# Splitting the gpsimd engine's wait for the second layer's row indices into one wait per half of the index table

A Trainium2 kernel in raw Bass, reviewed for correctness before it was run.

## The reference

~~~python
import numpy as np
import jax
import jax.numpy as jnp
def _softmax(x, axis=-1):
    return jax.nn.softmax(x, axis=axis)
def _gelu(x):
    return jax.nn.gelu(x, approximate=True)
def _silu(x):
    return jax.nn.silu(x)
def _sigmoid(x):
    return jax.nn.sigmoid(x)
def _layernorm(x, axis=-1, eps=1e-05):
    m = jnp.mean(x, axis=axis, keepdims=True)
    v = jnp.var(x, axis=axis, keepdims=True)
    return (x - m) / jnp.sqrt(v + eps)
def _scatter_add(tgt, idx, src, axis=0):
    return tgt.at[idx].add(src)
def _segment_sum(src, seg, n):
    return jax.ops.segment_sum(src, seg, n)
kernel_name = 'mk_gnn_preln_d2_gnn_r8_1e8d78'
def setup_inputs(seed: int=0):
    np.random.seed(seed)
    _w = jnp.asarray
    def _rec_inputs():
        import jax
        import jax.numpy as jnp
        _gk = jax.random.key(seed)
        x = -0.0001126 + 1 * jax.random.normal(jax.random.fold_in(_gk, 1), (3750, 256), jnp.float32)
        src = jax.random.randint(jax.random.fold_in(_gk, 2), (120000,), 0, 3750, jnp.int32)
        dst = jnp.minimum((3750 * jax.random.uniform(jax.random.fold_in(_gk, 3), (120000,)) ** 2.0).astype(jnp.int32), 29999)
        _o = jnp.argsort(dst, stable=True)
        src = src[_o]
        dst = dst[_o]
        edge_type_8 = jax.random.randint(jax.random.fold_in(_gk, 12), (120000,), 0, 8, jnp.int32)
        return (x, src, dst, edge_type_8)
    x, src, dst, edge_type_8 = _rec_inputs()
    def _L0_gnn_setup():
        import jax, jax.numpy as jnp
        import numpy as np
        N_NODES = 3750
        N_EDGES = 60000
        IN_FEAT = 256
        OUT_FEAT = 256
        N_RELS = 8
        N_HEADS = 4
        HEAD_DIM = OUT_FEAT // N_HEADS
        LEAKY_SLOPE = 0.2
        key = jax.random.key(seed)
        ks = jax.random.split(key, 8)
        inputs = jax.random.normal(ks[0], (N_NODES, IN_FEAT), dtype=jnp.float32)
        conv_weights = jax.random.normal(ks[1], (N_RELS, N_HEADS, IN_FEAT, HEAD_DIM), dtype=jnp.float32) * (1.0 / np.sqrt(IN_FEAT))
        attn_l = jax.random.normal(ks[2], (N_RELS, N_HEADS, HEAD_DIM), dtype=jnp.float32) * 0.1
        attn_r = jax.random.normal(ks[3], (N_RELS, N_HEADS, HEAD_DIM), dtype=jnp.float32) * 0.1
        h_bias = jax.random.normal(ks[4], (OUT_FEAT,), dtype=jnp.float32) * 0.02
        edge_src = jax.random.randint(ks[5], (N_EDGES,), 0, N_NODES, dtype=jnp.int32)
        edge_dst = jax.random.randint(ks[6], (N_EDGES,), 0, N_NODES, dtype=jnp.int32)
        edge_type = jax.random.randint(ks[7], (N_EDGES,), 0, N_RELS, dtype=jnp.int32)
        return {'inputs': inputs, 'conv_weights': conv_weights, 'attn_l': attn_l, 'attn_r': attn_r, 'h_bias': h_bias, 'edge_src': edge_src, 'edge_dst': edge_dst, 'edge_type': edge_type}
    _L0_gnn_all = _L0_gnn_setup()
    _L0_gnn_in = {k: v for k, v in _L0_gnn_all.items() if k in ('conv_weights', 'attn_l', 'attn_r', 'h_bias')}
    del _L0_gnn_all
    def _L1_gnn_setup():
        import jax, jax.numpy as jnp
        import numpy as np
        N_NODES = 2500
        N_EDGES = 80000
        D = 256
        N_RELS = 8
        N_BASES = 4
        LN_EPS = 1e-05
        key = jax.random.key(seed)
        ks = jax.random.split(key, 8)
        node_feats = jax.random.normal(ks[0], (N_NODES, D), dtype=jnp.float32)
        src = jax.random.randint(ks[1], (N_EDGES,), 0, N_NODES, dtype=jnp.int32)
        dst = jax.random.randint(ks[2], (N_EDGES,), 0, N_NODES, dtype=jnp.int32)
        edge_types = jax.random.randint(ks[3], (N_EDGES,), 0, N_RELS, dtype=jnp.int32)
        basis = jax.random.normal(ks[4], (N_BASES, D, D), dtype=jnp.float32) * (1.0 / np.sqrt(D))
        comp = jax.random.normal(ks[5], (N_RELS, N_BASES), dtype=jnp.float32) * (1.0 / np.sqrt(N_BASES))
        loop_w = jax.random.normal(ks[6], (D, D), dtype=jnp.float32) * (1.0 / np.sqrt(D))
        h_bias = jnp.zeros((D,), dtype=jnp.float32)
        ln_gamma = jnp.ones((D,), dtype=jnp.float32)
        ln_beta = jnp.zeros((D,), dtype=jnp.float32)
        return {'node_feats': node_feats, 'src': src, 'dst': dst, 'edge_types': edge_types, 'basis': basis, 'comp': comp, 'loop_w': loop_w, 'h_bias': h_bias, 'ln_gamma': ln_gamma, 'ln_beta': ln_beta}
    _L1_gnn_all = _L1_gnn_setup()
    _L1_gnn_in = {k: v for k, v in _L1_gnn_all.items() if k in ('basis', 'comp', 'loop_w', 'h_bias', 'ln_gamma', 'ln_beta')}
    del _L1_gnn_all
    return {'x': x, 'src': src, 'dst': dst, 'edge_type_8': edge_type_8, 'L0_gnn_conv_weights': _L0_gnn_in['conv_weights'], 'L0_gnn_attn_l': _L0_gnn_in['attn_l'], 'L0_gnn_attn_r': _L0_gnn_in['attn_r'], 'L0_gnn_h_bias': _L0_gnn_in['h_bias'], 'L1_gnn_basis': _L1_gnn_in['basis'], 'L1_gnn_comp': _L1_gnn_in['comp'], 'L1_gnn_loop_w': _L1_gnn_in['loop_w'], 'L1_gnn_h_bias': _L1_gnn_in['h_bias'], 'L1_gnn_ln_gamma': _L1_gnn_in['ln_gamma'], 'L1_gnn_ln_beta': _L1_gnn_in['ln_beta']}
def reference(x, src, dst, edge_type_8, L0_gnn_conv_weights, L0_gnn_attn_l, L0_gnn_attn_r, L0_gnn_h_bias, L1_gnn_basis, L1_gnn_comp, L1_gnn_loop_w, L1_gnn_h_bias, L1_gnn_ln_gamma, L1_gnn_ln_beta):
    import jax
    import jax.numpy as jnp
    def _L0_gnn_ref(inputs, conv_weights, attn_l, attn_r, h_bias, edge_src, edge_dst, edge_type):
        import jax, jax.numpy as jnp
        import numpy as np
        N_NODES = 3750
        N_EDGES = 60000
        IN_FEAT = 256
        OUT_FEAT = 256
        N_RELS = 8
        N_HEADS = 4
        HEAD_DIM = OUT_FEAT // N_HEADS
        LEAKY_SLOPE = 0.2
        feat_all = jnp.einsum('ni,rhid->rnhd', inputs, conv_weights)
        feat_src_e = feat_all[edge_type, edge_src]
        feat_dst_e = feat_all[edge_type, edge_dst]
        el = jnp.sum(feat_src_e * attn_l[edge_type], axis=-1)
        er = jnp.sum(feat_dst_e * attn_r[edge_type], axis=-1)
        e = jax.nn.leaky_relu(el + er, negative_slope=LEAKY_SLOPE)
        m = jax.ops.segment_max(e, edge_dst, num_segments=N_NODES)
        ex = jnp.exp(e - m[edge_dst])
        denom = jax.ops.segment_sum(ex, edge_dst, num_segments=N_NODES)
        alpha = ex / denom[edge_dst]
        h = jax.ops.segment_sum(alpha[..., None] * feat_src_e, edge_dst, num_segments=N_NODES)
        h = h.reshape(N_NODES, OUT_FEAT) + h_bias
        return h
    def _L1_gnn_ref(node_feats, src, dst, edge_types, basis, comp, loop_w, h_bias, ln_gamma, ln_beta):
        import jax, jax.numpy as jnp
        import numpy as np
        N_NODES = 2500
        N_EDGES = 80000
        D = 256
        N_RELS = 8
        N_BASES = 4
        LN_EPS = 1e-05
        W = jnp.einsum('rb,bio->rio', comp, basis)
        h_all = jnp.einsum('ni,rio->nro', node_feats, W)
        msgs = h_all[src, edge_types]
        agg = jax.ops.segment_sum(msgs, dst, num_segments=node_feats.shape[0])
        rgcn_out = agg + node_feats @ loop_w + h_bias
        h = jax.nn.gelu(rgcn_out + node_feats, approximate=False)
        mu = jnp.mean(h, axis=-1, keepdims=True)
        var = jnp.mean(jnp.square(h - mu), axis=-1, keepdims=True)
        return (h - mu) * jax.lax.rsqrt(var + LN_EPS) * ln_gamma + ln_beta
    h = jnp.maximum(_layernorm(x, axis=-1), 0.0)
    x = x + _L0_gnn_ref(h, L0_gnn_conv_weights, L0_gnn_attn_l, L0_gnn_attn_r, L0_gnn_h_bias, src, dst, edge_type_8)
    h = jnp.maximum(_layernorm(x, axis=-1), 0.0)
    x = x + _L1_gnn_ref(h, src, dst, edge_type_8, L1_gnn_basis, L1_gnn_comp, L1_gnn_loop_w, L1_gnn_h_bias, L1_gnn_ln_gamma, L1_gnn_ln_beta)
    return x
_drawn_inputs = setup_inputs
def setup_inputs(seed=0):
    import zlib
    import numpy as np
    out = dict(_drawn_inputs(seed))
    spreads = {'L1_gnn_h_bias': (0.0, 0.455), 'L1_gnn_ln_gamma': (1.0, 0.2), 'L1_gnn_ln_beta': (0.0, 0.1)}
    factors = {'L0_gnn_h_bias': 2.68}
    for name, (base, spread) in spreads.items():
        noise = np.random.default_rng([zlib.crc32(name.encode()), seed]).standard_normal(out[name].shape)
        drawn = base * np.exp(spread * noise) if base else spread * noise
        out[name] = jnp.asarray(drawn.astype(out[name].dtype))
    for name, factor in factors.items():
        out[name] = (out[name] * factor).astype(out[name].dtype)
    return out
~~~

## The kernel before

This version passed the check below.

Parts that the change does not touch are left out, as marked.

~~~python
from contextlib import ExitStack
import concourse.bass as bass
import numpy as np
from concourse import mybir
N, E, D, NREL, NH, HD = 3750, 120000, 256, 8, 4, 64
NB = 30
TAIL = N - (NB - 1) * 128
PAIRS = (E + NB * 255) // 256
CH = 2 * PAIRS
G = 32
KT = -(-CH // 128)
PAD = KT * 128 - CH
GROUPS = [(PAD, G - PAD)] + [(k, G) for k in range(G, KT * 128, G)]
LEAD = 256
TWOS = -(-E // 256)
NUNIT = TWOS + NB - 1
RING = 40
PLACES = 12
TOLD = 4
SETS = -(-NUNIT // 8)
BY_ACT = G - 8
GROUPS1 = [(k, min(16, NUNIT - k)) for k in range(0, NUNIT, 16)]
BEGINS = [b * E // (NB - 1) // 256 for b in range(NB - 1)] + [TWOS - 1]
ENDS = [(3 * i, 3 * i + 3, 3 * i + 4, 3 * i + 5, 3 * i + 6) for i in range(8)] + [
    (24, 26, 27, 28, 29), (26, 27, 29, 29, None), (27, NB, 31, None, None)]
ER, EC = 125, 960
PARTS = (slice(0, 112), slice(112, ER))
EP = LEAD + E + 128
ROW0 = D + NH
WIDE = NREL * (ROW0 + NH)
CW = 424
FAR = 1048576.0
NEG = -1e30
CUT = 1e31
BIG = float(2.0**100)
F32, I32, BF16, FR = mybir.dt.float32, mybir.dt.int32, mybir.dt.bfloat16, mybir.dt.float32r
UPPER = -4096
ND = 5
CUTS = 15
SIGNS = 21
TURN = 25
EASED = 15
ALU = mybir.AluOpType
ACT = mybir.ActivationFunctionType
AX = mybir.AxisListType.X
VE, SE, SYE, TE = mybir.EngineType.DVE, mybir.EngineType.Activation, mybir.EngineType.SP, mybir.EngineType.PE
def program(nc, x, src, dst, et, w0, al, ar, hb0, basis, comp, loopw, hb1, gam, bet, out):
    tab0 = nc.dram_tensor("tab0", [NB * 128 * NREL, ROW0], F32).ap()
    tab1 = nc.dram_tensor("tab1", [NB * 128 * NREL, D], F32).ap()
    w1d = nc.dram_tensor("w1d", [128, 2, 2048], F32).ap()
    xn = nc.dram_tensor("xn", [NB, 128, D], F32).ap()
    tab1p = tab1.rearrange("(q r) f -> q (r f)", r=NREL)
    sdst = nc.dram_tensor("sdst", [EP, 1], F32).ap()
    skey = nc.dram_tensor("skey", [EP, 1], F32).ap()
    okey = nc.dram_tensor("okey", [E], F32).ap()
    place = nc.dram_tensor("place", [N, 1], F32).ap()
    dlt = nc.dram_tensor("dlt", [KT * 128, 128], BF16).ap()
    typ = nc.dram_tensor("typ", [KT * 128, 128], BF16).ap()
    qd = nc.dram_tensor("qd", [KT * 128, 127], F32).ap()
    maskd = nc.dram_tensor("maskd", [6, KT, 4, 4, G], F32).ap()
    rtot = nc.dram_tensor("rtot", [ER], F32).ap()
    ctx = ExitStack()
    with ctx:
        def sb(name, shape, dt=F32):
            return ctx.enter_context(nc.sbuf_tensor(name, shape, dt))
        def sem(name):
            return ctx.enter_context(nc.semaphore(name))
        def over(name, shape, dt, at):
            return nc.alloc_sbuf_tensor_at(name, shape, dt, offset=at)[tuple(slice(None) for _ in shape)]
        X = sb("X", [128, NB, D])
        acc_at = nc.sbuf_base
        x_at = acc_at - 4 * NB * D
        ACC = sb("ACC", [128, NB * ROW0])
        z_at = nc.sbuf_base
        Z = sb("Z", [128, 2 * G * ROW0])
        FE = Z.rearrange("p (s k f) -> p s k f", s=2, f=ROW0)
        STF = Z[:, 0:2 * NREL * ROW0].rearrange("p (s n) -> p s n", s=2)
        ST = Z[:, 0:2 * NREL * ROW0].rearrange("p (s r f) -> p s r f", s=2, f=ROW0)
        z0 = 2 * NREL * ROW0
        W0 = Z[:, z0:z0 + 4096].rearrange("p (c n) -> p c n", c=2)
        BAS = Z[:, z0 + 4096:z0 + 6144].rearrange("p (c b o) -> p c b o", c=2, b=4)
        PRD = Z[:, z0 + 6144:z0 + 8192]
        oh_at = nc.sbuf_base
        OHZ = sb("OHZ", [128, 2 * G * 128])
        OH = OHZ.rearrange("p (s k d) -> p s k d", s=2, d=128)
        ERB = ACC[:, 6656:6656 + NB * 32]
        DLB = OHZ[:, G * 128:].bitcast(BF16).rearrange("p (s k e) -> p s k e", s=2, e=128)
        ALR = (OHZ[:, 4800:6848], Z[:, z0 + 4096:z0 + 6144])
        DN, SN, TN, KN, JN = (OHZ[0:ER, EC * i:EC * (i + 1)] for i in range(5))
        TK = OHZ[:, 4800:5824].rearrange("p (t e) -> p t e", e=128)
        TL = OHZ[:, 5824:6848].rearrange("p (t e) -> p t e", e=128)
        H = OHZ[:, 6848:7360].rearrange("p (s f) -> p s f", s=2)
        MR = OHZ[0:48, 7360:7872].rearrange("p (g h k) -> p g h k", g=4, h=4)
# ... lines 94 to 96 left out
        DL = sb("DL", [128, KT * 128], BF16)
        KI = sb("KI", [128, KT * 128], I32)
        td_at = nc.sbuf_base
        TD = sb("TD", [128, KT, 128])
        TY = TD[:, :, :].rearrange("p t e -> p (t e)").bitcast(BF16).rearrange("p (s c) -> p s c", s=2)
        iob = sb("iob", [128, 128])
        IDX = sb("IDX", [128, 130])
# ... lines 104 to 112 left out
        WH = over("wh0", [128, 2, WIDE], FR, acc_at)
        WX = over("wx0", [128, 2, WIDE], FR, z_at + 4 * z0 + 32768)
        HX = over("hx0", [128, 2, 2, 256], FR, acc_at + 8 * WIDE)
        W1 = over("w1", [128, 2, 2048], F32, x_at)
        ST1 = over("st1", [128, 4, 512], F32, x_at + 16384)
        XB = over("xb", [128, 2, D], F32, x_at + 24576)
        HT = over("ht", [128, 2, 128], F32, x_at + 26624)
        LWS = over("lws", [128, 2, D], F32, x_at + 27648)
        HB0 = over("hb0s", [128, D], F32, x_at + 29696)
        HB1 = over("hb1s", [1, D], F32, wex_at)
        HXA = over("hxa", [128, 2, ND, 256], FR, dl_at)
        ELB = sb("ELB", [128, ND, 32])
        MT = ACC[:, 5632:7680]
# ... lines 126 to 157 left out
        ERM = sb("ERM", [128, 1024])
        TLB = ERM[:, 0:512].bitcast(BF16).rearrange("p (t e) -> p t e", e=128)
        TYB = ERM[:, 512:1024].bitcast(BF16).rearrange("p (t e) -> p t e", e=128)
        ERG = sb("ERG", [128, G // 2, 96], BF16)
        TI = OHZ[:, 1920:2944].bitcast(I32).rearrange("p (t e) -> p t e", e=128)
# ... lines 163 to 176 left out
        SEL = OHZ[:, 0:2048].rearrange("p (a t c) -> p a t c", a=2, t=KT)
        TDF = TD[:, :, :].rearrange("p t e -> p (t e)")
# ... lines 179 to 182 left out
        EV = sb("EV", [128, G * 4])
        E2 = sb("E2", [128, G * 4])
        QQ = sb("QQ", [128, 129])
        FBW = sb("FBW", [128, 2, 128])
        FW, BW = FBW[:, 0, :], FBW[:, 1, :]
        MXZ = sb("MXZ", [128, 2, 128])
        MX, ZR = MXZ[:, 0, :], MXZ[:, 1, :]
        EX = sb("EX", [128, 128])
        HTL = HT, FBW, MXZ
        PK = sb("PK", [128, 2])
        RV = sb("RV", [1, 2, 128])
        MK = sb("MK", [1, 6, 128])
        MA = sb("MA", [128, 6, KT])
        MB = sb("MB", [128, 4, KT])
        MC = sb("MC", [128, 2, KT])
        sf = sb("sf", [1, 128])
        tb = sb("tb", [1, 128])
        CF = sb("CF", [1, 2, 128])
        CC = sb("CC", [128, 2])
# ... lines 202 to 213 left out
        PB = [ctx.enter_context(nc.psum_tensor(f"PB{i}", [128, 512], F32)) for i in range(8)]
# ... lines 215 to 314 left out
        s_sr, s_pair, s_add, s_acc, s_o1, s_ge, s_pl = (
            sem(f"s_{n}") for n in ("sr", "pair", "add", "acc", "o1", "ge", "pl"))
        s_sg, s_ki = sem("s_sg"), sem("s_ki")
        o_dve, o_act, o_pool = (sem(f"o_{n}") for n in ("dve", "act", "pool"))
        d_x = [sem(f"d_x{i}") for i in range(6)]
# ... lines 320 to 345 left out
        NG = len(GROUPS)
        full = (NB - 1) * 128
        XS = ((0, 2), (2, 6), (6, 14), (14, 22), (22, NB - 1))
        NORMS = [(0, 2), (2, 3), (3, 6)] + [(a, a + 3) for a in range(6, NB, 3)]
        NPAIR = CH // 2
        FIN = len(NORMS) + 1
        VISITS = KT // 2
# ... lines 353 to 407 left out
        LATE = finished_in(NG - 1)
# ... lines 409 to 533 left out
            sp.wait_ge(s_m, 2)
            sp.dma_start(qd.rearrange("(t p) e -> p t e", p=128), TK[:, :, 0:127]).then_inc(d_qd, 16)
            sp.wait_ge(s_mr, 1)
            sp.dma_start(maskd.rearrange("i t g h k -> (i t) (g h k)"), OHZ[0:48, 7360:7872]).then_inc(d_mk, 16)
            def load_targets(g):
                k0, n = GROUPS[g]
                sp.dma_start(DLB[:, g % 2, 0:n, :].rearrange("p k e -> p (k e)"),
                             dlt[k0:k0 + n, :].rearrange("(o k) e -> o (k e)", o=1).to_broadcast([128, n * 128])
                             ).then_inc(d_dlb[g % 2], 16)
            def load_types(g):
                k0, n = GROUPS[g]
                a = -(-n // 8)
                sp.dma_start(TY[0:32 * a, g % 2, 0:128 * n // a],
                             typ[k0:k0 + n, :].rearrange("(a k) e -> a (k e)", a=a).unsqueeze(1).to_broadcast([a, 32, 128 * n // a])
                             ).then_inc(d_ty[g % 2], 16)
            def load_masks(g):
                k0, n = GROUPS[g]
                w = 4 // mask_loads(g)
                for h in range(0, 4, w):
                    sp.dma_start(MK[:, :, n * h:n * h + n * w],
                                 maskd[:, k0 // 128, k0 % 128 // G, h:h + w, k0 % G:k0 % G + n].rearrange("(o i) h k -> o i (h k)", o=1)).then_inc(d_gm, 16)
            def load_steps(g):
                k0, n = GROUPS[g]
                sp.dma_start(QQ[0:4 * n, 1:128],
                             qd[k0:k0 + n, :].unsqueeze(0).to_broadcast([4, n, 127])).then_inc(d_gq, 16)
            sp.wait_ge(d_dlt, 16)
            sp.wait_ge(s_er, 1)
            load_targets(0)
            sp.wait_ge(d_typ, 16)
            load_types(0)
            sp.wait_ge(d_mk, 16)
            load_masks(0)
            sp.wait_ge(d_qd, 16)
            load_steps(0)
            load_targets(1)
            load_types(1)
            def load_block(r):
                if r > 1:
                    sp.wait_ge(s_h, NB + r - 1)
                    sp.wait_ge(d_xn[r % 2], 16 * (r // 2))
                t = block_rows(sp, SYE, r, x)
                sp.dma_start(XB[0:t.shape[0], r % 2, :], t).then_inc(d_xb[r % 2], 16)
            def store_block(r):
                sp.wait_ge(s_xn, r + 1)
                sp.dma_start(xn[r], XB[:, r % 2, :]).then_inc(d_xn[r % 2], 16)
            def store_table(r):
                t = block_rows(sp, SYE, r, tab1p)
                for j in range(4):
                    sp.wait_ge(s_ev, moved(r, j))
                    sp.dma_start(t[:, 512 * j:512 * j + 512], ST1[:, j, :]).then_inc(d_st[j], 16)
            sp.wait_ge(s_mm, 5 * NB)
            sp.wait_ge(s_ev, 3 * NB)
            sp.wait_ge(d_el, 16 * ND)
            sp.wait_ge(d_w1, 32)
            for i in range(2):
                sp.wait_ge(d_tab[i], 16 * (NB // 2 + 2 * i))
            sp.wait_ge(s_h, NB)
            sp.dma_start(W1[:, :, :], w1d).then_inc(d_wj, 16)
            sp.dma_start(LWS[:, :, :], loopw.rearrange("(c p) o -> p c o", p=128)).then_inc(d_wj, 16)
            sp.dma_start(HB1[:, :], hb1.rearrange("(o n) -> o n", o=1)).then_inc(d_wj, 16)
            sp.dma_start(HB0[:, :], hb0.rearrange("(o n) -> o n", o=1).to_broadcast([128, D])).then_inc(d_hb, 16)
            sp.wait_ge(s_prm, 1)
            load_block(0)
            load_block(1)
            for g in range(NG):
                if g + 1 < NG:
                    sp.wait_ge(s_z, g + 1)
                    load_masks(g + 1)
                    sp.wait_ge(s_mx, g + 1)
                    load_steps(g + 1)
                if g + 2 < NG:
                    sp.wait_ge(s_sc, all_scored(g))
                    load_targets(g + 2)
                    sp.wait_ge(s_ty, all_scored(g))
                    load_types(g + 2)
                r = finished_in(g)
                if 0 <= r < LATE:
                    store_block(r)
                    load_block(r + 2)
                    store_table(r)
            sp.wait_ge(s_fx, NG)
            for i, t in ((2, gam), (3, bet)):
                sp.dma_start(rows[:, i, :], t.rearrange("(o n) -> o n", o=1).to_broadcast([128, D])).then_inc(d_rows, 16)
            store_block(LATE)
            load_block(LATE + 2)
            store_block(LATE + 1)
            store_table(LATE)
            store_block(LATE + 2)
            store_table(LATE + 1)
            store_table(LATE + 2)
            for i in range(2):
                sp.wait_ge(d_xn[i], 16 * NB // 2)
            for j in range(4):
                sp.wait_ge(d_st[j], 16 * NB)
            sp.wait_ge(s_own, NB)
            for b in range(0, NB, 5):
                sp.dma_start(X[:, b:b + 5, :], xn[b:b + 5].rearrange("b p f -> p b f")).then_inc(d_back, 16)
            for b in range(NB):
                t = block_rows(sp, SYE, b, out)
                sp.wait_ge(s_pl, b + 1)
                sp.dma_start(t, X[0:t.shape[0], b, :]).then_inc(d_out, 16)
            sp.wait_ge(d_out, NB * 16)
        @block.gpsimd
        def _(pool):
            o = Order(o_pool)
            pool.memset(IDX[:, :], 0.0).then_inc(*o.of())
            pool.memset(MX[:, :], 0.0).then_inc(*o.of())
            pool.memset(ZR[:, :], 0.0).then_inc(*o.of())
            pool.memset(ones[:, :], 1.0).then_inc(*o.of())
            pool.memset(zer[:, :], 0.0).then_inc(*o.of())
            pool.memset(QQ[:, :], 0.0).then_inc(*o.of())
            pool.memset(sp4[:, :], 0.0).then_inc(*o.of())
            pool.memset(cnp[:, :], 0.0).then_inc(*o.of())
            pool.iota(iob[:, :], [[1, 128]], base=0, channel_multiplier=0,
                      allow_small_or_imprecise_dtypes=True).then_inc(*o.of())
            pool.iota(io30[:, :], [[1, NB]], base=0, channel_multiplier=0,
                      allow_small_or_imprecise_dtypes=True).then_inc(*o.of())
            pool.iota(key16[:, :], [[32, 4], [1, 4]], base=0, channel_multiplier=0,
                      allow_small_or_imprecise_dtypes=True).then_inc(*o.of())
            pool.iota(kid[:, :], [[128, KT]], base=0, channel_multiplier=1,
                      allow_small_or_imprecise_dtypes=True).then_inc(*o.of())
            pool.wait_ge(*o.last())
            pool.affine_select(out=ident[:, :], in_=ident[:, :], compare_op=ALU.not_equal, fill=1.0,
                               base=0, pattern=[[-1, 128]], channel_multiplier=1).then_inc(*o.of(s_const))
            pool.affine_select(out=MX[:, :], in_=MX[:, :], compare_op=ALU.not_equal, fill=1.0,
                               base=-127, pattern=[[-1, 128]], channel_multiplier=1).then_inc(*o.of())
            pool.affine_select(out=ZR[:, :], in_=ZR[:, :], compare_op=ALU.not_equal, fill=1.0,
                               base=127, pattern=[[-1, 128]], channel_multiplier=1).then_inc(*o.of(s_const))
            for j in range(4):
                pool.wait_ge(d_w[j], 16)
            pool.dma_start(cmp_[:, :], comp.rearrange("(o r) b -> o (r b)", o=1).to_broadcast([128, 32])).then_inc(d_m, 16)
            pool.wait_ge(s_zero, 2)
            pool.dma_start(nxi[0:ER - 1, :], dst[EC:E].rearrange("(p c) -> p c", c=EC)[:, 0:1]).then_inc(d_e[2], 16)
            pool.wait_ge(s_wx, 8)
            for c in range(2):
                pool.wait_ge(d_a[c], 16)
            for i in range(8):
                a, c, u = i // 4, i // 2 % 2, i % 2
                n = slice(1024 * u, 1024 * u + 1024)
                if i > 1:
                    pool.wait_ge(s_fr, i - 1)
                pool.tensor_tensor(PRD[:, n], W0[:, c, n], ALR[a][:, n], ALU.mult).then_inc(*o.of(s_fm))
            pool.wait_ge(d_b, 32)
            pool.wait_ge(d_m, 16)
            pool.wait_ge(s_wh, 8)
            pool.wait_ge(s_fr, 8)
            def relation_weights(c, relations):
                for r in relations:
                    w = (PRD, W0[:, 0, :])[c][:, 256 * r:256 * r + 256]
                    pool.tensor_scalar(w, BAS[:, c, 0, :], cmp_[:, 4 * r:4 * r + 1], None, ALU.mult).then_inc(*o.of())
                    for b in range(1, 4):
                        pool.wait_ge(*o.last())
                        pool.tensor_scalar(MT[:, 512:768], BAS[:, c, b, :], cmp_[:, 4 * r + b:4 * r + b + 1],
                                           None, ALU.mult).then_inc(*o.of())
                        pool.wait_ge(*o.last())
                        pool.tensor_tensor(w, w, MT[:, 512:768], ALU.add).then_inc(
                            *o.of(s_w1p if r == NREL - 1 and b == 3 else None))
            relation_weights(0, range(NREL))
            relation_weights(1, range(3))
            pool.wait_ge(s_flag, 1)
            pool.wait_ge(d_key, 10 * 16)
            sort_if_needed(pool)
            relation_weights(1, range(3, 5))
            pool.wait_ge(s_off, 1)
            for t in range(KT):
                at = bass.IndirectOffsetOnAxis(ap=offi[:, t:t + 1], axis=0)
                pool.indirect_dma_start(TD[:, t, :], None, sdst, at).then_inc(d_off, 16)
                pool.indirect_dma_start(TK[:, t, :], None, skey, at).then_inc(d_off, 16)
            relation_weights(1, range(5, NREL))
            def fetch(g):
                k0, n = GROUPS[g]
                for k in range(n):
                    if g >= 2:
                        if k % 4 == 0:
                            pool.wait_ge(s_pair, min(pair_no(g - 2, k // 2 + 2), pair_no(g - 1, 0)))
                        if k == 4:
                            pool.wait_ge(s_es, g)
                        elif k == 24:
                            pool.wait_ge(s_sc, scored(g, 0))
                    at = bass.IndirectOffsetOnAxis(ap=KI[:, k0 + k:k0 + k + 1], axis=0)
                    pool.indirect_dma_start(rows0(g)[:, k, :], None, tab0, at).then_inc(d_fe[g % 2], 16)
            pool.wait_ge(s_mm, 5 * NB)
            pool.wait_ge(s_ev, 3 * NB)
            pool.wait_ge(s_kt, VISITS)
            pool.wait_ge(d_el, 16 * ND)
            pool.wait_ge(d_w1, 32)
            for i in range(2):
                pool.wait_ge(d_tab[i], 16 * (NB // 2 + 2 * i))
            for g in range(NG):
                fetch(g)
            pool.wait_ge(s_es, NG)
            for t in range(KT):
                at = bass.IndirectOffsetOnAxis(ap=offi1[:, t:t + 1], axis=0)
                pool.indirect_dma_start(TD[:, t, :], None, sdst, at).then_inc(d_off, 16)
                pool.indirect_dma_start(ERM[:, 128 * t:128 * t + 128], None, skey, at).then_inc(d_off, 16)
            pool.wait_ge(d_off, 16 * 4 * KT)
            pool.tensor_tensor(TD[:, :, :], TD[:, :, :], lo1[:, :].unsqueeze(2).to_broadcast([128, KT, 128]),
                               ALU.subtract).then_inc(*o.of(s_loc))
            for j in range(4):
                pool.wait_ge(d_st[j], 16 * NB)
            pool.wait_ge(s_ki, 2)
            for c in range(2 * TWOS):
                if c % 8 == 0 and c >= 2 * RING:
                    pool.wait_ge(s_pair, told(c // 2 + 4 - RING + NB - 1))
                at = bass.IndirectOffsetOnAxis(ap=KI[:, c:c + 1], axis=0)
                k = D * (c % (2 * RING))
                pool.indirect_dma_start(ROWS1[:, k:k + D], None, tab1, at).then_inc(d_r[c // 8 % (RING // 4)], 16)
        @block.vector
        def _(dv):
            o = Order(o_dve)
            dv.memset(X[:, NB - 1, :], 0.0).then_inc(*o.of(s_zero))
            dv.memset(nxi[:, :], 1 << 20).then_inc(*o.of(s_zero))
            dv.wait_ge(s_const, 1)
            dv.tensor_copy(idb[:, :], ident[:, :]).then_inc(*o.of())
            dv.tensor_copy(pid[:, 0:1], kid[:, 0:1]).then_inc(*o.of())
            dv.wait_ge(*o.last())
            dv.tensor_scalar(pid[:, 1:2], pid[:, 0:1], 28, 2, ALU.bitwise_and, ALU.logical_shift_right).then_inc(*o.of())
            dv.wait_ge(*o.last())
            dv.tensor_scalar(pid[:, 0:1], pid[:, 0:1], 99, None, ALU.bitwise_and).then_inc(*o.of())
            dv.wait_ge(*o.last())
            dv.tensor_copy(own[:, :], pid[:, :]).then_inc(*o.of())
            dv.wait_ge(*o.last())
            dv.tensor_scalar(pick[:, :], key16[:, :], own[:, 0:1], None, ALU.is_equal).then_inc(*o.of(s_pick))
            def norm_scale(a, b, no):
                dv.wait_ge(*o.last())
                dv.tensor_scalar(ve[:, a:b], mv[:, a:b, 1], 1e-5, None, ALU.add).then_inc(*o.of(s_ve))
                dv.wait_ge(s_sd, no)
                dv.reciprocal(rs[:, a:b], sd[:, a:b]).then_inc(*o.of())
                dv.wait_ge(*o.last())
                dv.scalar_tensor_tensor(nmr[:, a:b], mv[:, a:b, 0], -1.0, rs[:, a:b], ALU.mult,
                                        ALU.mult).then_inc(*o.of(s_nm))
            def first_stats(k):
                dv.wait_ge(d_x[x_of(k)], 16)
                dv.wait_ge(*o.last(2))
                dv.bn_stats(st6[:, k, :], X[:, k, :]).then_inc(*o.of())
                dv.wait_ge(*o.last())
                dv.bn_aggr(mv[:, k, :], st6[:, k, :]).then_inc(*o.of())
            def first_norm(i):
                a, b = NORMS[i]
                for k in range(a, b):
                    first_stats(k)
                norm_scale(a, b, i + 1)
            def split(raw, rest, tmp):
                dv.wait_ge(*o.last())
                dv.tensor_scalar(tmp.bitcast(I32), raw.bitcast(I32), UPPER, None, ALU.bitwise_and).then_inc(*o.of(s_wm))
                dv.wait_ge(*o.last())
                dv.tensor_tensor(rest, raw, tmp, ALU.subtract).then_inc(*o.of(s_wx))
            def flat(t):
                return t.rearrange("p c n -> p (c n)")
            def remainder(b):
                s = b % 2
                t = PB[6 + s][:, 0:256]
                dv.wait_ge(s_tr, b + 1)
                if b > 1:
                    dv.wait_ge(s_hi, b - 1)
                dv.wait_ge(*o.last(2))
                dv.tensor_scalar(H0[:, s, :].bitcast(I32), t.bitcast(I32), UPPER, None,
                                 ALU.bitwise_and).then_inc(*o.of(s_hm))
                if reuses_hx(b):
                    dv.wait_ge(s_mm, product_no(b - 2, 4))
                dv.wait_ge(*o.last())
                dv.tensor_tensor(hx_of(b, 1), t, H0[:, s, :], ALU.subtract).then_inc(*o.of(s_lo))
            def fold(i):
                a, c, u = i // 4, i // 2 % 2, i % 2
                n, w = slice(1024 * u, 1024 * u + 1024), 32 * a + 16 * u
                dv.wait_ge(s_fm, i + 1)
                dv.wait_ge(*o.last(2))
                dv.tensor_reduce(wel[:, c, w:w + 16], PRD[:, n].rearrange("p (n d) -> p n d", d=HD), AX,
                                 ALU.add).then_inc(*o.of(s_fr))
            def first_columns(b):
                s = b % 2
                dv.wait_ge(s_mm, product_no(b, 0))
                if b > 1:
                    dv.wait_ge(d_tab[s], stores(b))
                dv.wait_ge(*o.last(2))
                if b >= ND:
                    dv.tensor_copy(STF[:, s, 0:CW], PB[0][:, 0:CW]).then_inc(*o.of(s_e0))
                else:
                    dv.tensor_copy(ST[:, s, 0:2, 0:D], PB[0][:, :].rearrange("p (r f) -> p r f", r=2)).then_inc(*o.of(s_e0))
            def units_first():
                def on(ins):
                    ins.then_inc(*o.of())
                    dv.wait_ge(*o.last())
                def over_chunks(t):
                    return t.unsqueeze(1).to_broadcast([128, KT, NB])
                later, sooner = slice(1, NB), slice(0, NB - 1)
                dv.wait_ge(*o.last())
                on(dv.tensor_tensor_scan(inc[:, :], rct[:, :], zer[:, :], 0.0, ALU.add, ALU.add))
                on(dv.tensor_tensor(bse[:, :], inc[:, :], rct[:, :], ALU.subtract))
                on(dv.tensor_copy(nbi[:, :], bse[:, :]))
                on(dv.tensor_scalar(nbi[:, :], nbi[:, :], 8, None, ALU.arith_shift_right))
                on(dv.tensor_copy(nbf[:, :], nbi[:, :]))
                on(dv.tensor_tensor(nbf[:, :], nbf[:, :], io30[:, :], ALU.add))
                on(dv.tensor_scalar(from30, nbf[:, :], 2.0, None, ALU.mult))
                on(dv.tensor_tensor(nch[:, :], rst[:, :], bse[:, :], ALU.subtract))
                on(dv.scalar_tensor_tensor(step30[:, later], nch[:, later], -256.0, nch[:, sooner], ALU.add, ALU.subtract))
                on(dv.tensor_copy(step30[:, 0:1], nch[:, 0:1]))
                on(dv.tensor_tensor(home30[:, later], prm[:, later], prm[:, sooner], ALU.subtract))
                on(dv.tensor_copy(home30[:, 0:1], prm[:, 0:1]))
                yield
                on(dv.tensor_tensor(after_, over_chunks(from30), kid[:, :].unsqueeze(2).to_broadcast([128, KT, NB]), ALU.is_le))
                on(dv.tensor_reduce(lo1[:, :], after_, AX, ALU.add))
                on(dv.tensor_tensor(by_, after_, over_chunks(step30), ALU.mult))
                on(dv.tensor_reduce(off1[:, :], by_, AX, ALU.add))
                yield
                on(dv.scalar_tensor_tensor(off1[:, :], kid[:, :], 128.0, off1[:, :], ALU.mult, ALU.add))
                on(dv.tensor_scalar(off1[:, :], off1[:, :], float(E), None, ALU.min))
                on(dv.tensor_scalar(offi1[:, :], off1[:, :], float(LEAD), None, ALU.add))
                yield
                localize()
                yield
                types_of_edges()
                yield
                move_tiles(0)
                on(dv.tensor_scalar(off1[:, :], lo1[:, :], 1.0, None, ALU.subtract))
                on(dv.scalar_tensor_tensor(chunk1[:, :], off1[:, :], -2.0, kid[:, 0:1].to_broadcast([128, KT]), ALU.mult, ALU.add))
                on(dv.tensor_scalar(chunk2[:, :], chunk1[:, :], 128.0, None, ALU.add))
                on(dv.tensor_scalar(row64[:, :], kid[0:KT, 0:1], 64.0, None, ALU.mult))
                yield
                move_tiles(1)
                dv.tensor_copy(bkc[:, :], off1[:, :]).then_inc(*o.of(s_bkc))
                on(dv.tensor_tensor(by_, after_, over_chunks(home30), ALU.mult))
                on(dv.tensor_reduce(lo1[:, :], by_, AX, ALU.add))
                yield
                move_tiles(2)
                on(dv.tensor_scalar(lo1[:, :], lo1[:, :], 128.0, None, ALU.mult))
                dv.tensor_scalar(nbi[:, :], prm[:, :], 128.0, None, ALU.mult).then_inc(*o.of(s_prm))
                yield
                move_tiles(3)
                yield
                dv.wait_ge(s_bt, 2)
                dv.wait_ge(*o.last())
                ranks_ = PB[5][0:KT, 384:512:2]
                on(dv.tensor_scalar(unit_at[:, 0:64], ranks_, float(ROW0), None, ALU.mult))
                on(dv.scalar_tensor_tensor(pair_f[:, :], iob[0:KT, 0:64], row64[:, 0:1], ranks_, ALU.add, ALU.subtract))
                on(dv.tensor_scalar(turn_i[:, :], pair_f[:, :], 1639.0, None, ALU.mult))
                on(dv.tensor_scalar(turn_i[:, :], turn_i[:, :], 16, None, ALU.arith_shift_right))
                on(dv.tensor_copy(turn_f[:, :], turn_i[:, :]))
                on(dv.scalar_tensor_tensor(pair_f[:, :], turn_f[:, :], -float(RING), pair_f[:, :], ALU.mult, ALU.add))
                on(dv.tensor_scalar(unit_at[:, 64:128], pair_f[:, :], 2.0 * D, None, ALU.mult))
            def localize():
                dv.wait_ge(d_off, 16 * 2 * KT)
                dv.wait_ge(*o.last(2))
                dv.tensor_tensor(TL[:, :, :], TD[:, :, :], lo[:, :].unsqueeze(2).to_broadcast([128, KT, 128]),
                                 ALU.subtract).then_inc(*o.of(s_loc))
                dv.wait_ge(*o.last())
                dv.tensor_copy(TLB[:, :, :], TL[:, :, :]).then_inc(*o.of(s_loc))
            def types_of_edges():
                dv.tensor_copy(TI, TK[:, :, :]).then_inc(*o.of())
                dv.wait_ge(*o.last())
                dv.tensor_scalar(TI, TI, 7, None, ALU.bitwise_and).then_inc(*o.of())
                dv.wait_ge(*o.last())
                dv.tensor_copy(TYB[:, :, :], TI).then_inc(*o.of(s_loc))
            def move_tiles(v):
                dv.wait_ge(s_pt, v + 1)
                dv.wait_ge(*o.last(2))
                dv.tensor_copy(DL[:, 256 * v:256 * v + 256], PB[5][:, 0:256]).then_inc(*o.of())
                dv.wait_ge(*o.last(2))
                dv.tensor_copy(KI[:, 256 * v:256 * v + 256], PB[5][:, 256:512]).then_inc(*o.of(s_kt))
                dv.wait_ge(*o.last())
            def ranks():
                def on(ins):
                    ins.then_inc(*o.of())
                    dv.wait_ge(*o.last())
                def over_ranks(t):
                    return t[:, 0:NB - 1].unsqueeze(1).to_broadcast([128, NB - 1, NB - 1])
                def down(t):
                    return t[:, 0:NB - 1].unsqueeze(2).to_broadcast([128, NB - 1, NB - 1])
                number = inc[:, 0:NB - 1].bitcast(I32)
                dv.wait_ge(*o.last())
                on(dv.tensor_tensor(bse[:, :], stt[:, 1:NB + 1], stt[:, 0:NB], ALU.subtract))
                on(dv.scalar_tensor_tensor(inc[:, :], bse[:, :], 32.0, io30[:, :], ALU.mult, ALU.add))
                on(dv.tensor_tensor(gt29, down(inc), over_ranks(inc), ALU.is_gt))
                on(dv.tensor_reduce(nch[:, 0:NB - 1], gt29, AX, ALU.add))
                yield
                on(dv.tensor_tensor(is29, over_ranks(nch), down(io30), ALU.is_equal))
                on(dv.tensor_tensor(gt29, is29, over_ranks(inc), ALU.mult))
                on(dv.tensor_reduce(nbf[:, 0:NB - 1], gt29, AX, ALU.add))
                yield
                on(dv.tensor_tensor(gt29, is29, over_ranks(stt), ALU.mult))
                on(dv.tensor_reduce(rst[:, 0:NB - 1], gt29, AX, ALU.add))
                on(dv.tensor_copy(nbi[:, 0:NB - 1], nbf[:, 0:NB - 1]))
                on(dv.tensor_scalar(number, nbi[:, 0:NB - 1], 31, None, ALU.bitwise_and))
                on(dv.tensor_copy(prm[:, 0:NB - 1], number))
                on(dv.tensor_scalar(nbi[:, 0:NB - 1], nbi[:, 0:NB - 1], 5, None, ALU.arith_shift_right))
                on(dv.tensor_copy(rct[:, 0:NB - 1], nbi[:, 0:NB - 1]))
                on(dv.tensor_copy(rst[:, NB - 1:NB], stt[:, NB - 1:NB]))
                on(dv.tensor_copy(rct[:, NB - 1:NB], bse[:, NB - 1:NB]))
                dv.memset(prm[:, NB - 1:NB], NB - 1.0).then_inc(*o.of())
                yield
            def edge_counts():
                dv.wait_ge(*o.last(2))
                dv.memset(MK[0:1, 0:2, 0:KT], 0.0).then_inc(*o.of())
                dv.wait_ge(*o.last())
                dv.memset(MK[0:1, 0, 0:1], -1.0).then_inc(*o.of(s_minus))
                i = MA[:, 0, :].bitcast(I32)
                dv.wait_ge(*o.last())
                dv.tensor_copy(i, kid[:, :]).then_inc(*o.of())
                dv.wait_ge(*o.last())
                dv.tensor_scalar(i, i, G - 1, None, ALU.bitwise_and).then_inc(*o.of())
                dv.wait_ge(*o.last())
                dv.tensor_copy(MA[:, 1, :], i).then_inc(*o.of())
                dv.wait_ge(*o.last())
# ... lines 937 to 1193 left out
            def attend(g):
# ... lines 1195 to 1226 left out
                L, B = RV[:, 0, 0:R], RV[:, 1, 0:R]
# ... lines 1228 to 1385 left out
            for i in range(2):
                dv.wait_ge(s_pt, VISITS + i + 1)
                dv.tensor_scalar(KI[:, 512 * i:512 * i + 512], PB[6 + i][:, :], 0.25, None, ALU.add).then_inc(*o.of(s_ki))
            def onehot(i):
                k0, n = 16 * i, min(16, 2 * NUNIT - 16 * i)
# ... lines 1391 to 1445 left out
        def _(ac):
# ... lines 1447 to 1568 left out
            for g in range(NG):
                k0, n = GROUPS[g]
                R = 4 * n
# ... lines 1572 to 1619 left out
        def _(pe):
# ... lines 1621 to 1828 left out
            for g in range(NG):
                k0, n = GROUPS[g]
                R = 4 * n
# ... lines 1832 to 1882 left out
            for r in range(LATE, NB):
                own_product_of(r)
            pe.wait_ge(s_ki, 2)
            pe.wait_ge(s_kt, VISITS + 2)
            pe.wait_ge(s_own, NB)
# ... lines 1888 to 1898 left out
_INS = ['x', 'src', 'dst', 'edge_type_8', 'L0_gnn_conv_weights', 'L0_gnn_attn_l', 'L0_gnn_attn_r', 'L0_gnn_h_bias',
        'L1_gnn_basis', 'L1_gnn_comp', 'L1_gnn_loop_w', 'L1_gnn_h_bias', 'L1_gnn_ln_gamma', 'L1_gnn_ln_beta']
def kernel(**inputs):
# ... lines 1902 to 1905 left out
    for name in _INS:
# ... lines 1907 to 1911 left out
        args.append(nc.dram_tensor(f"in_{name}", a.shape, mybir.dt.from_np(a.dtype), kind="ExternalInput").ap())
    o = nc.dram_tensor("out_0", (N, D), F32, kind="ExternalOutput").ap()
# ... lines 1914 to 1917 left out
~~~

## The change

Before the second layer's row gathers start, the vector engine writes the index table `KI` in two halves of 512 columns, each from its own PSUM bank. The gpsimd queue used to wait for both halves. Now it waits for the first half before gather 0 and for the second half only when it reaches column 512, so the gathers that fill the `ROWS1` ring start sooner.

~~~diff
--- before.py
+++ after.py
@@ -730,10 +730,11 @@
             pool.tensor_tensor(TD[:, :, :], TD[:, :, :], lo1[:, :].unsqueeze(2).to_broadcast([128, KT, 128]),
                                ALU.subtract).then_inc(*o.of(s_loc))
             for j in range(4):
                 pool.wait_ge(d_st[j], 16 * NB)
-            pool.wait_ge(s_ki, 2)
             for c in range(2 * TWOS):
+                if c % 512 == 0:
+                    pool.wait_ge(s_ki, 1 + c // 512)
                 if c % 8 == 0 and c >= 2 * RING:
                     pool.wait_ge(s_pair, told(c // 2 + 4 - RING + NB - 1))
                 at = bass.IndirectOffsetOnAxis(ap=KI[:, c:c + 1], axis=0)
                 k = D * (c % (2 * RING))
~~~

## The check

The check is the build for the chip, then a run in the instruction-level simulator with its race detector on. The run must end, and the outputs must be finite and agree with the reference within bounds. The ways it can end:

A. it passes
B. a data race: two accesses to the same memory (SBUF, PSUM or DRAM) that nothing orders, a PSUM bank conflict among them
C. a semaphore race: a wait that different increments can meet, or an increment or clear that is not ordered with a wait and can change what the wait sees
D. deadlock or hang: instructions wait on each other for ever, whether the build finds the cycle, the simulator stops, or the run times out
E. NaN or inf turns up in an output or on the way
F. wrong values: finite, but they differ from the reference by more than the check allows
G. a read of memory that was never written or still holds another tile's data, or an access out of bounds
H. the build refuses the kernel: no space, an operand or instruction that the hardware rules do not allow, or a check of the builder such as low-precision accumulation
I. the chip stops the program with an error

## The review, before the run

**Index columns.** `2 * TWOS` is 2·469 = 938, so `c % 512 == 0` holds at c = 0 and c = 512, giving waits for 1 and 2. The vector engine writes `KI[:, 512 * i:512 * i + 512]` and increments `s_ki` once per half. Gathers 0..511 read only the first half, and 512..937 read only the second. The late write to columns 512..1023 shares no byte with the early reads. Safe.

**Semaphore.** The visible increments of `s_ki` are these two, both from one in-order engine, so value 1 can only mean the first half. `s_const` is already used this way: gpsimd increments it twice, and the vector engine waits for 1. `pe.wait_ge(s_ki, 2)` is unchanged. Safe.

**Deadlock.** The second half needs `s_pt` at `VISITS + 2`, which comes from PE work placed before PE's own `s_ki` wait. No visible line makes that work wait for a `d_r` gather. From c = 80 gpsimd waits on `s_pair`, as before. Safe.

**Gather source.** `tab1` is complete because `pool.wait_ge(d_st[j], 16 * NB)` still precedes the loop. The gathers into `ERM` and `TD` are covered by `d_off`, and neither is touched by gpsimd in the loop. Safe.

**Gather destination.** This place deserves the least trust, because the old wait also protected the memory that the gathers write. Gathers 0..79 fill the whole ring with no wait other than `s_ki`; the `s_pair` guard starts at `c >= 2 * RING` = 80. The ring is 80·256 = 20480 words per partition, if rows stay at four bytes.

The definition of `ROWS1` is not shown, but few places can hold it:
- `X` receives `xn` again for the second layer.
- `ACC` seems to be in use, since `unit_at[:, 0:64]` is rank times `ROW0`, the stride of `ACC`.
- `Z` holds 2·32·260 = 16640 words, so the ring should spill 3840 words into `OHZ`, columns 0..3839.
- `RING = 40` is the largest multiple of four that stays below `OHZ` column 4096.

The same `OHZ` columns hold `SEL = OHZ[:, 0:2048]`, shaped (2, KT, 128). `chunk1` and `chunk2` (`chunk1` plus 128) look like the one-hot positions that build `SEL`. They map each unit's chunk to its compact edge chunk, in the same tile or the one before.

PE would multiply `ERM` by `SEL` into `PB[6]` and `PB[7]`. That fits the `0.25` added before the integer conversion, where `move_tiles` uses plain copies. `SEL` cannot live through the first layer, because `OH` slot 0 occupies those words, so it must be built and read just before the `KI` writes.

With the ring at the start of `Z`, `SEL` covers ring words 16640..18687, which are gathers 65..72. The second bank's products read tiles 4..7: about `OHZ` 512..1023 and 1536..2047, inside gathers 67..72. With `s_ki >= 2`, the vector engine had seen `s_pt` at `VISITS + 2`, so every read of `SEL` was finished. With `s_ki >= 1`, only the first bank's products are known to be done.

No visible wait then orders PE's second batch before gathers 67..72. In time PE probably finishes long before gather 67 is issued, so values would likely be right. A detector that goes by ordering should still report a PE read against a DMA write.

**Numerics and build.** No operand, shape or value changes. The PSUM banks are used as before.

The main doubt is that the lines for `ROWS1` and PE's use of `SEL` are hidden. If the two do not overlap, the change passes.

A 27%, B 65%, C 3%, D 1%, E 1%, F 1%, G 1%, H 0.5%, I 0.5%

Forecast: B

## The result

The version failed with a data race.

~~~text
RaceCondition: Single-core race (core 0)
WRITE(rows1_62) without proper synchronization with prior op READ(OHZ) which is PE instruction #4396, but this WRITE is only synchronized with PE instructions through #4395. The current op is SDMA packets on SWDGE queue 0 (qPoolDynamic) engines 0,1,2,3,4,5,6,7,8,9,10,11,12,13,14,15 (#1097 on engine 0).
Prior Instruction I-32427 :  PE Matmult out=[dt.float32@PB7_set:[[512, 128], [1, 128]]] in=[dt.float32@OHZ_set+512:[[8192, 128], [1, 128]], dt.float32@ERM_set+512:[[1024, 128], [1, 128]]] start_tensor_calc=True stop_tensor_calc=False tile_size=(128, 128) tile_position=(0, 0) 
Current Instruction I-6241 :  PL DMACopy out=[dt.float32@rows1_62_set+17152:[[20480, 128], [1, 256]]] in=[dt.float32@tab1_set:[[256, 30720], [1, 256]], dt.int32@KI_set+67:[[1024, 128], [1, 1]], R[Pool_last_index_6239]] queue=qPoolDynamic mode=Copy oob_is_err=True cce_op=AluOpType.bypass single_packet=False ant_dge_precooked=False  update:S[d_r8]+=16
~~~

## The repair

A later version passed the same check. Against the failing version:

~~~diff
--- before.py
+++ after.py
@@ -726,20 +726,20 @@
                 at = bass.IndirectOffsetOnAxis(ap=offi1[:, t:t + 1], axis=0)
                 pool.indirect_dma_start(TD[:, t, :], None, sdst, at).then_inc(d_off, 16)
                 pool.indirect_dma_start(ERM[:, 128 * t:128 * t + 128], None, skey, at).then_inc(d_off, 16)
             pool.wait_ge(d_off, 16 * 4 * KT)
             pool.tensor_tensor(TD[:, :, :], TD[:, :, :], lo1[:, :].unsqueeze(2).to_broadcast([128, KT, 128]),
                                ALU.subtract).then_inc(*o.of(s_loc))
             for j in range(4):
                 pool.wait_ge(d_st[j], 16 * NB)
             for c in range(2 * TWOS):
-                if c % 512 == 0:
-                    pool.wait_ge(s_ki, 1 + c // 512)
+                if c % 64 == 0 and c < 128:
+                    pool.wait_ge(s_ki, 1 + c // 64)
                 if c % 8 == 0 and c >= 2 * RING:
                     pool.wait_ge(s_pair, told(c // 2 + 4 - RING + NB - 1))
                 at = bass.IndirectOffsetOnAxis(ap=KI[:, c:c + 1], axis=0)
                 k = D * (c % (2 * RING))
                 pool.indirect_dma_start(ROWS1[:, k:k + D], None, tab1, at).then_inc(d_r[c // 8 % (RING // 4)], 16)
         @block.vector
         def _(dv):
             o = Order(o_dve)
             dv.memset(X[:, NB - 1, :], 0.0).then_inc(*o.of(s_zero))
~~~

## Why

The old `pool.wait_ge(s_ki, 2)` did two jobs. It made the whole index table `KI` ready, and it held every second-layer gather until PE had finished reading the operands in `OHZ` from which both halves of `KI` are made. The change kept the first job and weakened the second: before gather 512, `s_ki` told gpsimd only about the first half's products.

**The addresses.** The message places the write at `rows1_62_set+17152`, with its index at `KI_set+67`. In the loop, `k = D * (c % (2 * RING))` gives 256 · 67 = 17152 at c = 67. The semaphore agrees: `d_r[c // 8 % (RING // 4)]` is `d_r[8]`, and the message shows `S[d_r8]`.

The read is `OHZ_set+512`, 128 columns, multiplied with `ERM_set+512` into `PB7`. `SEL = OHZ[:, 0:2048]` has shape (2, KT, 128) with KT = 8, so column 512 is `SEL[:, 0, 4, :]`, and `ERM` column 512 is tile 4.

`Z` has 2·32·260 = 16640 words, and `OHZ` is allocated next. If the ring starts where `Z` starts, gather 65 begins exactly at `OHZ` column 0. Gather 67 then covers `OHZ` columns 512 to 767, which contain the operand just named. `ROWS1`'s own definition is not shown, but the reported overlap agrees with this placement.

**The order.** The vector engine waits `s_pt` at `VISITS + 1`, copies `PB[6]` into the first half of `KI` and raises `s_ki` to 1. It then waits `VISITS + 2` for `PB[7]`. A gpsimd queue that waited only for `s_ki >= 1` therefore knows about PE work up to the first bank. The tool says the same: the write is synchronized with PE "through #4395", and #4396 is a matmul into `PB7` that opens a group (`start_tensor_calc=True`).

Gathers 65 and 66 cover tiles 0 to 3 of `SEL[:, 0]`, which fits with no report on them. Gather 67 is the first to reach tile 4. The other guard, on `s_pair`, starts only at `c >= 2 * RING`, which is 80. In the failing loop the second `s_ki` wait came only at c = 512.

**The repair.** The two changed lines wait for `s_ki >= 1` at c = 0 and for `s_ki >= 2` at c = 64. Gather 63 ends at ring word 16383, still in `Z`. Gather 64 takes words 16384 to 16639, the last of `Z`. Every gather into `OHZ` now follows the second `s_ki` increment, and so the `s_pt` value that closes the second bank.

The wait at 64 also covers the index columns from 512 on, so the wait at 512 is no longer needed. This is a real ordering, so it cures the fault and does not merely silence the report. The first 64 gathers keep the early start. Both changed lines belong to the cure.

**Not settled.** PE's code for these products is not shown. Which further `SEL` tiles the second bank reads, in particular from `SEL[:, 1]`, is therefore unknown, as is how long that batch takes. The message calls the read the prior operation, so in the simulator's order it preceded the reported write. Whether the values would have come out right was not run.

## On a chip

It could do harm: the Trainium skill's "Trainium Architecture — The Big Picture" says engines synchronize only through semaphores, so nothing stops gather 67 from overwriting an operand in `OHZ` that PE has yet to read, which would corrupt index columns from 512 on. With 67 gathers issued ahead of it PE would probably win in practice, but that rests on inference from the code and was not run.

## The review in hindsight

The review was right, down to the pair of accesses and the first gather at risk. The deciding step was the remark that "the old wait also protected the memory that the gathers write". It took the split wait as a guard on the destination as well as on the index columns.

It then laid the ring from the start of `Z`, subtracted 16640 words, and found `SEL` under gathers 65 to 72. It put the second bank's tiles at "`OHZ` 512..1023 and 1536..2047, inside gathers 67..72". The message names gather 67 and `OHZ` column 512.

It also checked that the only other guard, on `s_pair`, begins at 80, too late to help. The placement of `ROWS1` and PE's use of `SEL` were inferred from sizes and names, and the review said so. The run agrees with both, and shows the ring rows to be float32 as it supposed.

## What to carry to other kernels

When a wait is split or moved later, list everything it ordered: the data the consumer reads, and also every earlier reader and writer of the memory the consumer overwrites. Lay the destination over its neighbours in words and find the first trip that enters memory another engine may still read or write; the stronger wait must stand before that trip. A ring's reuse guard does not protect its first pass.
